# A change to a kernel

A Trainium2 kernel in raw Bass. Each change is traced through the code before it is run; then its result is given, and at the end why.

## The inputs

From the reference program:

~~~python
kernel_name = 'mk_early_fusion_embed_d1_tok_img1024_r4_407cf3'
~~~

The reference program's inputs, by name, type and shape:

~~~text
x: float32 [8, 1, 256, 256]
x_txt: int32 [8, 128]
L0_tok_vector_field: float32 [256, 256, 2]
L0_tok_nabla_w: float32 [2, 1, 3, 3]
L0_tok_div_w: float32 [1, 2, 3, 3]
L0_txt_emb: float32 [8000, 256]
L0_txt_Wq: float32 [4, 256, 256]
L0_txt_Wk: float32 [4, 256, 256]
L0_txt_Wv: float32 [4, 256, 256]
L0_txt_Wc: float32 [4, 256, 256]
L0_txt_W1: float32 [4, 256, 1024]
L0_txt_b1: float32 [4, 1024]
L0_txt_W2: float32 [4, 1024, 256]
L0_txt_b2: float32 [4, 256]
L0_txt_g1: float32 [4, 256]
L0_txt_be1: float32 [4, 256]
L0_txt_g2: float32 [4, 256]
L0_txt_be2: float32 [4, 256]
L0_attn_sink_bias: float32 []
L0_attn_Wq: float32 [256, 256]
L0_attn_bq: float32 [256]
L0_attn_Wk: float32 [64, 256]
L0_attn_bk: float32 [64]
L0_attn_Wv: float32 [64, 256]
L0_attn_bv: float32 [64]
L0_attn_Wo: float32 [256, 256]
L0_attn_bo: float32 [256]
L0_ffn_W_fc: float32 [1024, 256]
L0_ffn_W_proj: float32 [256, 1024]
~~~

## The kernel

This version passes the check below. Parts that the changes do not touch are left out, as marked.

~~~python
from contextlib import ExitStack
import concourse.bass as bass
from concourse import mybir
F32 = mybir.dt.float32
BF16 = mybir.dt.bfloat16
I32 = mybir.dt.int32
U32 = mybir.dt.uint32
ALU = mybir.AluOpType
ACT = mybir.ActivationFunctionType
AX = mybir.AxisListType
P = 128
B, IMG = 8, 256
D, KC = 256, 2
SEQ = 128
VOCAB = 8000
LAYERS, TH, TKD, M = 4, 16, 16, 1024
MC = M // P
TOK = IMG + SEQ
TT = TOK // P
WIN, FH, FKV, HD = 64, 8, 2, 32
EPS = 1e-5
ITERS = 10
PAIRS = B // 2
RPP = IMG // 64
SLOTS = 2 * ITERS
HALF = 8
MASKED = -65536.0
STEPS = 5
SCALE_T = float(TKD) ** -0.5
SCALE_F = float(HD) ** -0.5
ORDER = [("A", 0), ("A", 1), ("F", 0), ("A", 2), ("F", 1), ("A", 3), ("F", 2), ("F", 3)]
SLOTS_IN = {"A": 3, "F": 2}
def build(nc, d, out):
    with ExitStack() as ctx:
        def sb(name, shape, dt=F32):
            return ctx.enter_context(nc.sbuf_tensor(name, shape, dt))
        def ps(name, shape, dt=F32):
            return ctx.enter_context(nc.psum_tensor(name, shape, dt))
        def sem(name):
            return ctx.enter_context(nc.semaphore(name))
        filtered = nc.dram_tensor("filtered", (2, B, IMG, IMG), F32, kind="Internal").ap()
        ident = sb("ident", [P, P])
        ident_h = sb("ident_h", [P, P], BF16)
        up_shift = sb("up_shift", [P, P])
        down_shift = sb("down_shift", [P, P])
        edge = sb("edge", [1, P])
        ones = sb("ones", [P, 4 * P])
        mask = sb("mask", [P, 2, 4, P], BF16)
        head_mask = sb("head_mask", [P, HALF])
        ones_pad = sb("ones_pad", [P, 2, 2 * TKD])
        pow_half = sb("pow_half", [P, 4])
        row_mask = sb("row_mask", [P, 4])
        bq_m = sb("bq_m", [P, KC, 4])
        eps_c = sb("eps_c", [P, 4])
        pe = sb("pe", [P, D])
        taps = sb("taps", [P, 36])
        taps_std = sb("taps_std", [P, 36])
        taps_diff = sb("taps_diff", [P, 36])
        general_f = sb("general_f", [P, 1])
        general = sb("general", [P, 1], I32)
        tokens = sb("tokens", [P, B], I32)
        tok_f = sb("tok_f", [P, B])
        tok_neg = sb("tok_neg", [P, B])
        tok_idx = sb("tok_idx", [P, B], U32)
        h = sb("h", [P, B, D])
        w_attn = sb("w_attn", [P, KC, 4 * D])
        w1 = sb("w1", [P, KC, M])
        w2 = sb("w2", [P, MC, D])
        vecs = sb("vecs", [P, 5, D])
        b1 = sb("b1", [P, MC])
        hT = sb("hT", [P, KC, D])
        qT = sb("qT", [P, KC, D])
        km_all = sb("km", [P, KC * 2 * HALF * P])
        km = km_all[:].rearrange("p (g t h k) -> p g t h k", g=KC, t=2, h=HALF)
        v = sb("v", [P, 2, TH, 2 * TKD])
        prob = sb("prob", [P, 2, HALF, P])
        probT = sb("probT", [P, HALF, P])
        neg_max = sb("neg_max", [P, 2, HALF])
        rden = sb("rden", [P, 2, KC, P])
        attnT = sb("attnT", [P, KC, D])
        hidT = sb("hidT", [P, MC, D])
        stats = sb("stats", [P, TT, 6])
        mv = sb("mv", [P, TT, 2])
        var_eps = sb("var_eps", [P, TT])
        rstd = sb("rstd", [P, TT])
        o_all = sb("o_all", [P, PAIRS, RPP, IMG])
        vf = sb("vf", [P, 2, RPP, IMG])
        vq = sb("vq", [P, 2, RPP, IMG])
        u = sb("u", [P, RPP, IMG + 1])
        f3 = sb("f3", [P, 3, RPP, IMG])
        fa, fb, q_st = f3[:, 0], f3[:, 1], f3[:, 2]
        p1 = sb("p1", [P, RPP, IMG])
        p0 = sb("p0", [P, RPP, IMG + 1])
        f_out = sb("f_out", [P, RPP, IMG])
        wq_f = sb("wq_f", [P, KC, D])
        wk_f = sb("wk_f", [P, KC, FKV, P])
        wv_f = sb("wv_f", [P, KC, FKV * HD])
# ... lines 98 to 120 left out
        qz = f3[:, :, :, :].rearrange("p a r c -> p (a r c)")[:, 0:4 * KC * TOK].rearrange("p (r c t) -> p r c t", r=4, c=KC)
        spare = vf[:, :, :, :].rearrange("p a r c -> p (a r c)")
        spare2 = vq[:, :, :, :].rearrange("p a r c -> p (a r c)")
        mem = spare[:, 0:TT * D]
        mem_t = spare[:, TT * D:2 * TT * D]
        spikes = spare2[:, 0:TT * D]
        def ringed(t):
            return t[:, 0:4 * (IMG + 2)].rearrange("p (r c) -> p r c", r=4)
        gen_u = ringed(x[:].rearrange("p a t n -> p (a t n)"))
        gen_p = [ringed(xn2[:].rearrange("p a t n -> p (a t n)")), ringed(prob[:].rearrange("p a h k -> p (a h k)"))]
# ... lines 131 to 135 left out
        probT_flat = probT[:].rearrange("p h k -> p (h k)")
        gen_o, gen_w = rows2(probT_flat[:, 0:512]), rows2(probT_flat[:, 512:1024])
        halo = ps("halo", [P, 2, IMG])
        ps_s = [ps(f"ps_s{i}", [P, HALF, P]) for i in range(2)]
        ps_t = ps("ps_t", [P, 2, 512])
        ps_m = ps("ps_m", [P, 512])
        s_flat = [t[:, :, :].rearrange("p h k -> p (h k)") for t in ps_s]
        quad = [s_flat[0][:, 0:512], s_flat[0][:, 512:1024], s_flat[1][:, 0:512], s_flat[1][:, 512:1024]]
        sums = [ps_m, quad[0]]
        t_flat = ps_t[:, :, :].rearrange("p a n -> p (a n)")
        t_heads = t_flat.rearrange("p (h k) -> p h k", h=HALF)
        halo_flat = halo[:, :, :].rearrange("p a n -> p (a n)")
        names = [
            "l_vec", "l_attn", "l_w1", "l_w2", "l_bc", "l_tok", "l_img", "l_fus", "st_img", "st_out", "g_emb",
            "l_taps",
            "c_pool", "c_scaled", "c_idx", "c_general",
            "pe_hT", "pe_q", "pe_k", "pe_v", "pe_s", "pe_pT", "pe_o", "pe_wc", "pe_ff1", "pe_ff2",
            "act_hT", "act_q", "act_k", "act_v", "act_exp", "act_pT", "act_ff1",
            "dve_max", "dve_attn", "dve_wc", "dve_ln1", "dve_ff2", "h_ready", "dve_stat", "pool_rstd", "pool_eps",
            "pe_halo", "act_tanh", "act_img", "dve_flux", "dve_div",
            "f_xt", "f_xnT_ps", "f_xnT", "f_q_ps", "f_q", "f_k_ps", "f_k", "f_v_ps", "f_v", "f_s", "f_max", "f_exp", "f_sink",
            "f_pT_ps", "f_pT", "f_o", "f_attn", "f_oT_ps", "f_oT", "f_y_ps", "f_y", "f_xn", "f_xn2", "f_xn2T_ps", "f_xn2T",
            "f_h_ps", "f_relu", "f_sq", "f_z_ps", "f_z", "f_out", "f_stat", "f_rstd", "f_eps",
            "chain",
            "gen_vf_in", "gen_free", "gen_o_in", "gen_tanh", "gen_u_done", "gen_halo_u", "gen_flux", "gen_halo_p", "gen_div",
            "gen_out", "gen_st", "gen_zero",
        ]
        s = {n: sem(n) for n in names}
        l_x = [sem(f"l_x{j}") for j in range(2)]
        block = ctx.enter_context(nc.Block())
        @block.sync
        def _(sp):
            sp.dma_start(taps[:, 0:18], d["nabla_w"].partition_broadcast(P)).then_inc(s["l_taps"], 16)
            sp.dma_start(taps[:, 18:36], d["div_w"].partition_broadcast(P)).then_inc(s["l_taps"], 16)
            sp.dma_start(tokens[:], d["tokens"]).then_inc(s["l_tok"], 16)
            sp.dma_start(pe[:], d["pe"]).then_inc(s["l_tok"], 16)
            for img in range(2):
                for comp in range(2):
                    sp.dma_start(vf[64 * img:64 * img + 64, comp], d["vf"][comp].rearrange("(p r) c -> p r c", r=RPP)).then_inc(s["l_img"], 16)
            for pair in range(PAIRS):
                sp.dma_start(o_all[:, pair], d["o"][2 * pair:2 * pair + 2].rearrange("b (p r) c -> (b p) r c", r=RPP)).then_inc(s["l_img"], 16)
            sp.dma_start(w_attn[:], d["w_attn"][0]).then_inc(s["l_attn"], 16)
            sp.dma_start(b1[:], d["b1"][0]).then_inc(s["l_bc"], 16)
# ... lines 179 to 186 left out
            which = sp.value_load(general[0:1, 0:1], min_val=0, max_val=1)
            with sp.If(which > 0):
                for k in range(2):
                    sp.dma_start(gen_vf[k], d["vf"][k].rearrange("(p r) c -> p r c", r=2)).then_inc(s["gen_vf_in"], 16)
                def ring_rows(t, done):
                    sp.dma_start(t[1:P, 0], t[0:P - 1, 2]).then_inc(done, 16)
                    sp.dma_start(t[0:P - 1, 3], t[1:P, 1]).then_inc(done, 16)
                with sp.Fori(0, B) as b:
                    sp.wait_ge(s["gen_free"], b + 1)
                    sp.dma_start(gen_o, d["o"][bass.ds(b, 1)].rearrange("b (p r) c -> p (b r) c", r=2)).then_inc(s["gen_o_in"], 16)
                    with sp.Fori(0, ITERS) as it:
                        sp.wait_ge(s["gen_u_done"], (ITERS + 1) * b + it + 2)
                        ring_rows(gen_u, s["gen_halo_u"])
                        sp.wait_ge(s["gen_flux"], ITERS * b + it + 1)
                        for k in range(2):
                            ring_rows(gen_p[k], s["gen_halo_p"])
# ... lines 203 to 205 left out
            def store_pair(l):
                sp.wait_ge(s["act_img"], l + 1)
                dst = filtered[0].rearrange("(a b) (p r) c -> a (b p) r c", b=2, r=RPP)
                dst = dst[l] if isinstance(l, int) else dst[bass.ds(l, 1)].rearrange("a p r c -> p (a r) c")
                sp.dma_start(dst, f_out[:]).then_inc(s["st_img"], 16)
            with sp.Fori(0, LAYERS - 1) as l:
# ... lines 212 to 216 left out
                sp.dma_start(w2[:], d["w2"][bass.ds(l + 1, 1)].rearrange("a p c n -> p (a c) n")).then_inc(s["l_w2"], 16)
                sp.wait_ge(s["h_ready"], 4 * l + 8)
                sp.dma_start(vecs[:], d["vecs"][bass.ds(l + 1, 1)].partition_broadcast(P).rearrange("p a v n -> p (a v) n")).then_inc(s["l_vec"], 16)
                sp.wait_ge(s["act_ff1"], 16 * l + 16)
                sp.dma_start(b1[:], d["b1"][bass.ds(l + 1, 1)].rearrange("a p m -> p (a m)")).then_inc(s["l_bc"], 16)
                store_pair(l)
            store_pair(LAYERS - 1)
            sp.wait_ge(s["st_img"], 16 * PAIRS + 16)
            out_v = out.rearrange("b (t p) n -> b p t n", p=P)
            def load_x(b, j):
                src = filtered[bass.ds(which, 1), bass.ds(b, 1)].rearrange("w b (t p) c -> p (w b t) c", p=P)
                sp.dma_start(x[:, j, 0:2], src).then_inc(l_x[j], 16)
            def store(b, j):
                sp.wait_ge(s["f_out"], b + 1)
                sp.dma_start(out_v[bass.ds(b, 1)].rearrange("b p t n -> p (b t) n"), x[:, j]).then_inc(s["st_out"], 16)
            for j in range(2):
                load_x(j, j)
            with sp.Fori(0, B // 2 - 1) as g:
                for j in range(2):
                    store(2 * g + j, j)
# ... lines 237 to 243 left out
        def _(pool):
            c = 0
            def const(ins):
                nonlocal c
                ins.then_inc(s["c_pool"], 1)
                c += 1
                pool.wait_ge(s["c_pool"], c)
            const(pool.memset(ones[:], 1.0))
            const(pool.memset(mask[:], 0.0))
            const(pool.affine_select(out=ident[:], in_=ones[:, 0:P], compare_op=ALU.is_equal, fill=0.0, base=0, pattern=[[-1, P]], channel_multiplier=1))
            const(pool.tensor_copy(ident_h[:], ident[:]))
            const(pool.affine_select(out=up_shift[:], in_=ones[:, 0:P], compare_op=ALU.is_equal, fill=0.0, base=-1, pattern=[[-1, P]], channel_multiplier=1))
            const(pool.affine_select(out=down_shift[:], in_=ones[:, 0:P], compare_op=ALU.is_equal, fill=0.0, base=1, pattern=[[-1, P]], channel_multiplier=1))
            const(pool.memset(up_shift[:, 63:64], 0.0))
            const(pool.memset(down_shift[:, 64:65], 0.0))
            const(pool.memset(edge[:], 0.0))
            const(pool.memset(edge[:, 63:64], -1.0))
            const(pool.memset(edge[:, 127:128], -1.0))
            const(pool.memset(pow_half[:], -0.5))
            const(pool.memset(eps_c[:], EPS))
            for first in range(2):
                for half in range(2):
                    m = mask[64 * half:64 * half + 64, first]
                    const(pool.affine_select(out=m, in_=m, compare_op=ALU.is_gt, fill=MASKED, base=0, pattern=[[0, 4], [1, P]], channel_multiplier=-1))
                    const(pool.affine_select(out=m, in_=m, compare_op=ALU.is_ge, fill=MASKED, base=WIN, pattern=[[0, 4], [-1, P]], channel_multiplier=1))
                    if first and half == 0:
                        const(pool.affine_select(out=m, in_=m, compare_op=ALU.is_ge, fill=MASKED, base=-WIN, pattern=[[0, 4], [1, P]], channel_multiplier=0))
            const(pool.memset(v_f[:, :, :, HD:], 1.0))
            const(pool.memset(v[:], 0.0))
            const(pool.memset(ones_pad[:], 0.0))
            for o in range(2):
                const(pool.memset(ones_pad[:, o, TKD * o:TKD * o + TKD], 1.0))
            for t in (xnT[:, :, 0:WIN], kT_f[:, :, 0:WIN], p0[:, :, 0:1]):
                const(pool.memset(t, 0.0))
            const(pool.memset(u[:, :, IMG:], -1.0))
            pool.wait_ge(s["c_idx"], 1)
            for b in range(B):
                pool.indirect_dma_start(h[:, b, :], None, d["emb"], bass.IndirectOffsetOnAxis(ap=tok_idx[:, b:b + 1], axis=0)).then_inc(s["g_emb"], 16)
            with pool.Fori(0, 2 * LAYERS * PAIRS) as n:
                pool.wait_ge(s["dve_stat"], n + 1)
                pool.tensor_tensor(var_eps[:, 0:2], mv[:, 0:2, 1], eps_c[:, 0:2], ALU.add).then_inc(s["pool_eps"], 1)
                pool.wait_ge(s["pool_eps"], n + 1)
                pool.tensor_tensor(rstd[:, 0:2], var_eps[:, 0:2], pow_half[:, 0:2], ALU.pow).then_inc(s["pool_rstd"], 1)
            with pool.Fori(0, 2 * B) as n:
                pool.wait_ge(s["f_stat"], n + 1)
                pool.tensor_tensor(var_eps[:], mv[:, :, 1], eps_c[:, 0:TT], ALU.add).then_inc(s["f_eps"], 1)
                pool.wait_ge(s["f_eps"], n + 1)
                pool.tensor_tensor(rstd[:], var_eps[:], pow_half[:, 0:TT], ALU.pow).then_inc(s["f_rstd"], 1)
        N_CONST = 13 + 9 + 5 + 3 + 1
        @block.tensor
        def _(pe_):
            mm, tr = pe_.matmul, pe_.transpose
            def filter_slot(l, k):
                if k % 2 == 0:
                    pe_.wait_ge(s["act_tanh"], ITERS * l + k // 2 + 1)
                    mm(halo[:, 0], up_shift[:], u[:, 0, 0:IMG], start=True, stop=False)
                    mm(halo[:, 0], edge[:], ones[0:1, 0:IMG], start=False, stop=True).then_inc(s["pe_halo"], 1)
                else:
                    pe_.wait_ge(s["dve_flux"], ITERS * l + k // 2 + 1)
                    mm(halo[:, 1], down_shift[:], p1[:, RPP - 1], start=True, stop=True).then_inc(s["pe_halo"], 1)
            def turn_h(l, place, bank):
                what, i = ORDER[place]
                pe_.wait_ge(s["h_ready"] if what == "A" else s["dve_ln1"], 4 * l + i + 1)
                for t in range(2):
                    for c in range(KC):
                        last = tr(bank[:, D * c + P * t:D * c + P * t + P], h[:, 2 * i + t, P * c:P * c + P], ident[:])
                last.then_inc(s["pe_hT"], 1)
            def scores(l, i, n):
                t, g = n // 2, n % 2
                if n == 0:
                    pe_.wait_ge(s["act_q"], 4 * l + i + 1)
                if n == 1:
                    pe_.wait_ge(s["act_v"], 4 * l + i + 1)
                if n < 2:
                    pe_.wait_ge(s["act_k"], 8 * l + 2 * i + g + 1)
                for half in range(2):
                    last = mm(ps_s[g][:, 4 * half:4 * half + 4].rearrange("p h k -> p (h k)"), qT[:, g, P * t:P * t + P],
                              km[:, g, t, 4 * half:4 * half + 4].rearrange("p h k -> p (h k)"), start=True, stop=True)
                last.then_inc(s["pe_s"], 1)
            def turn_probs(l, i, n, done):
                pe_.wait_ge(s["act_exp"], 16 * l + 4 * i + n + 1)
                if n == 0:
                    pe_.wait_ge(s["dve_ff2"], 4 * l + done + 1)
                    pe_.wait_ge(s["dve_wc"], 4 * l + i + 1)
                for hh in range(HALF):
                    last = tr(t_heads[:, hh], prob[:, n % 2, hh], ident[:])
                last.then_inc(s["pe_pT"], 1)
            def attend(l, i, n):
                t, g = n // 2, n % 2
                pe_.wait_ge(s["act_pT"], 16 * l + 4 * i + n + 1)
                for den in range(2):
                    for o in range(2):
                        for j in range(4):
                            hh = 2 * j + o
                            w = ones_pad[:, o] if den else v[:, t, HALF * g + hh]
                            last = mm(sums[t][32 * j:32 * j + 32, D * den + P * g:D * den + P * g + P], w, probT[:, hh],
                                      start=(o == 0), stop=(o == 1), skip_group_check=True)
                if g == 1:
                    last.then_inc(s["pe_o"], 1)
            def project(dst, w, m):
                for c in range(KC):
                    last = mm(dst, w_attn[:, c, D * w + P * m:D * w + P * m + P], hT[:, c], start=(c == 0), stop=(c == KC - 1))
                return last
            def ff1(l, i, ms):
                for m in ms:
                    for c in range(KC):
                        last = mm(quad[(m // 2 + 1) % 4][:, D * (m % 2):D * (m % 2) + D], w1[:, c, P * m:P * m + P], hT[:, c], start=(c == 0), stop=(c == KC - 1))
                    if m % 2:
                        last.then_inc(s["pe_ff1"], 1)
# ... lines 353 to 365 left out
            def part_a(l, i, place, done, slot, after_f):
                if place == 0 or after_f:
                    head(l, place)
                if after_f:
                    filter_slot(l, slot)
                project(quad[3][:, 0:D], 1, 1).then_inc(s["pe_k"], 1)
                for t in range(2):
                    for c in range(KC):
                        last = mm(quad[0][:, D * t:D * t + D], hT[:, c, P * t:P * t + P], w_attn[:, c, 2 * D:3 * D], start=(c == 0), stop=(c == KC - 1))
                last.then_inc(s["pe_v"], 1)
                pe_.wait_ge(s["act_v"], 4 * l + i + 1)
                scores(l, i, 0)
                scores(l, i, 1)
                filter_slot(l, slot + 1)
                turn_probs(l, i, 0, done)
                scores(l, i, 2)
                attend(l, i, 0)
                turn_probs(l, i, 1, done)
                scores(l, i, 3)
                filter_slot(l, slot + 2)
                attend(l, i, 1)
                turn_probs(l, i, 2, done)
                attend(l, i, 2)
                turn_probs(l, i, 3, done)
                turn_h(l, place + 1, quad[3])
                attend(l, i, 3)
                filter_slot(l, slot + 3)
                head(l, place + 1)
                pe_.wait_ge(s["dve_attn"], 8 * l + 2 * i + 2)
                for t in range(2):
                    for c in range(KC):
                        last = mm(ps_t[:, 1, D * t:D * t + D], attnT[:, c, P * t:P * t + P], w_attn[:, c, 3 * D:4 * D], start=(c == 0), stop=(c == KC - 1))
                last.then_inc(s["pe_wc"], 1)
            def part_f(l, i, place, slot, after_f):
                if after_f:
                    head(l, place)
                    filter_slot(l, slot)
                ff1(l, i, range(4, MC))
                filter_slot(l, slot + 1)
                if place + 1 < len(ORDER):
                    turn_h(l, place + 1, ps_m)
                if i == 0:
                    pe_.wait_ge(s["l_w2"], 16 * l + 16)
                pe_.wait_ge(s["dve_ff2"], 4 * l + i + 1)
                for t in range(2):
                    for m in range(MC):
                        if t == 0 and m % 2 == 0:
                            pe_.wait_ge(s["act_ff1"], 16 * l + 4 * i + m // 2 + 1)
                        last = mm(ps_t[:, 0, D * t:D * t + D], hidT[:, m, P * t:P * t + P], w2[:, m], start=(m == 0), stop=(m == MC - 1))
                last.then_inc(s["pe_ff2"], 1)
            pe_.wait_ge(s["c_pool"], N_CONST)
            with pe_.Fori(0, LAYERS) as l:
                turn_h(l, 0, ps_m)
# ... lines 419 to 499 left out
            def fuse_f(n, j):
# ... lines 501 to 514 left out
                for t in range(TT):
                    for m in range(MC):
                        if t == 0:
                            pe_.wait_ge(s["f_sq"], MC * n + m + 1)
                        if t == 0 and m == 0 and j == 1:
                            pe_.wait_ge(s["f_z"], n + 1)
                        last = mm(t_flat[:, D * t:D * t + D], hid_f[:, m, P * t:P * t + P], w_pr[:, m], start=(m == 0), stop=(m == MC - 1))
                last.then_inc(s["f_z_ps"], 1)
            pe_.wait_ge(s["l_fus"], 16 * 11)
            with pe_.Fori(0, B // 2) as g:
                for j in range(2):
                    fuse_a(2 * g + j, j)
# ... lines 527 to 529 left out
        def _(act):
            A = act.activation
            pending = []
            def flush():
                while pending:
                    pending.pop(0)()
            def filter_slot(l, k):
                if k % 2 == 0:
                    return
                def later():
                    act.wait_ge(s["dve_div"], ITERS * l + k // 2 + 1)
                    if k < SLOTS - 1:
                        A(u[:, :, 0:IMG], fa, ACT.Tanh).then_inc(s["act_tanh"], 1)
                    else:
                        act.wait_ge(s["st_img"], 16 * l + 16)
                        A(f_out[:], fa, ACT.Copy, scale=2.0).then_inc(s["act_img"], 1)
                pending.append(later)
            def exps(l, i, n):
                act.wait_ge(s["dve_max"], 16 * l + 4 * i + n + 1)
                for hh in range(HALF):
                    last = A(prob[:, n % 2, hh], ps_s[n % 2][:, hh], ACT.Exp, bias=neg_max[:, n % 2, hh:hh + 1])
                last.then_inc(s["act_exp"], 1)
            def probs_out(l, i, n):
                act.wait_ge(s["pe_pT"], 16 * l + 4 * i + n + 1)
                A(probT[:].rearrange("p h k -> p (h k)"), t_flat, ACT.Copy).then_inc(s["act_pT"], 1)
            def h_out(l, place, bank):
                act.wait_ge(s["pe_hT"], 8 * l + place + 1)
                A(hT[:].rearrange("p c n -> p (c n)"), bank, ACT.Copy).then_inc(s["act_hT"], 1)
            def keys_out(l, i, g):
                act.wait_ge(s["pe_k"], 8 * l + 2 * i + g + 1)
                for hh in range(HALF):
                    last = A(km[:, g, :, hh], quad[2 + g][:, 0:D].rearrange("p (t k) -> p t k", t=2), ACT.Copy, scale=head_mask[:, hh:hh + 1])
                last.then_inc(s["act_k"], 1)
            def part_a(l, i, place, slot):
                n = 4 * l + i + 1
                keys_out(l, i, 0)
                act.wait_ge(s["pe_q"], n)
                A(qT[:].rearrange("p c n -> p (c n)"), quad[1], ACT.Copy, scale=SCALE_T).then_inc(s["act_q"], 1)
                flush()
                act.wait_ge(s["pe_v"], n)
                for t in range(2):
                    src = quad[0][:, D * t:D * t + D].rearrange("p (j o k) -> p j o k", o=2, k=TKD)
                    dst = v[:, t].rearrange("p (j o) k -> p j o k", o=2)
                    for o in range(2):
                        last = A(dst[:, :, o, TKD * o:TKD * o + TKD], src[:, :, o], ACT.Copy)
                last.then_inc(s["act_v"], 1)
                keys_out(l, i, 1)
                filter_slot(l, slot)
                flush()
                exps(l, i, 0)
                exps(l, i, 1)
                probs_out(l, i, 0)
                filter_slot(l, slot + 1)
                flush()
                exps(l, i, 2)
                probs_out(l, i, 1)
                exps(l, i, 3)
                probs_out(l, i, 2)
                probs_out(l, i, 3)
                h_out(l, place + 1, quad[3])
                filter_slot(l, slot + 2)
                flush()
            def part_f(l, i, place, slot):
                act.wait_ge(s["l_bc"], 16 * l + 16)
                for m in range(MC):
                    if m == 4:
                        flush()
                    if m % 2 == 0:
                        act.wait_ge(s["pe_ff1"], 16 * l + 4 * i + m // 2 + 1)
                    last = A(hidT[:, m], quad[(m // 2 + 1) % 4][:, D * (m % 2):D * (m % 2) + D], ACT.Relu, bias=b1[:, m:m + 1])
                    if m % 2:
                        last.then_inc(s["act_ff1"], 1)
                filter_slot(l, slot)
                flush()
                if place + 1 < len(ORDER):
                    h_out(l, place + 1, ps_m[:])
                filter_slot(l, slot + 1)
            act.wait_ge(s["c_general"], 1)
            with act.If(act.value_load(general[0:1, 0:1], min_val=0, max_val=1) > 0):
                own = gen_u[:, 1:3, 1:IMG + 1]
                def sigmoid(src, count):
                    act.wait_ge(s["gen_u_done"], count)
                    A(own, src, ACT.Tanh).then_inc(s["gen_tanh"], 1)
                    act.wait_ge(s["gen_tanh"], count)
                    A(own, own, ACT.Copy, scale=0.5, bias=0.5).then_inc(s["gen_u_done"], 1)
                act.wait_ge(s["gen_zero"], 1)
                with act.Fori(0, B) as b:
                    act.wait_ge(s["gen_o_in"], 16 * b + 16)
                    sigmoid(gen_o, (ITERS + 1) * b + 1)
                    with act.Fori(0, ITERS) as it:
                        act.wait_ge(s["gen_div"], ITERS * b + it + 1)
                        sigmoid(gen_w, (ITERS + 1) * b + it + 2)
                act.wait_ge(s["gen_out"], B)
                act.wait_ge(s["gen_st"], 16 * B)
            act.wait_ge(s["c_pool"], N_CONST)
            act.wait_ge(s["l_img"], 16 * 8)
            act.wait_ge(s["c_scaled"], 3)
            with act.Fori(0, LAYERS) as l:
                A(u[:, :, 0:IMG], o_all[:, bass.ds(l, 1)].rearrange("p a r c -> p (a r) c"), ACT.Tanh).then_inc(s["act_tanh"], 1)
                h_out(l, 0, ps_m[:])
                slot = 0
                for place, (what, i) in enumerate(ORDER):
                    (part_a if what == "A" else part_f)(l, i, place, slot)
                    slot += SLOTS_IN[what]
                flush()
            def tile_exps(n, t):
                act.wait_ge(s["f_max"], TT * n + t + 1)
                for hh in range(FH):
                    last = A(prob[:, t % 2, hh], ps_s[t % 2][:, hh], ACT.Exp, bias=neg_max[:, t % 2, hh:hh + 1])
                last.then_inc(s["f_exp"], 1)
                A(sink_e[:, t % 2], neg_max[:, t % 2], ACT.Exp, bias=sink[:]).then_inc(s["f_sink"], 1)
            def tile_probs(n, t):
                act.wait_ge(s["f_pT_ps"], TT * n + t + 1)
                A(probT[:].rearrange("p h k -> p (h k)"), t_flat, ACT.Copy).then_inc(s["f_pT"], 1)
            def halves(dst, n_sem, n, done):
                act.wait_ge(n_sem, n + 1)
                A(dst[0], ps_m[:, 0:TOK], ACT.Copy)
                A(dst[1], halo_flat[:, 0:TOK], ACT.Copy).then_inc(done, 1)
            def fuse_a(n, j):
                halves([xnT[:, c, WIN:] for c in range(KC)], s["f_xnT_ps"], n, s["f_xnT"])
# ... lines 650 to 665 left out
            def fuse_f(n):
                halves([xn2T[:, c] for c in range(KC)], s["f_xn2T_ps"], n, s["f_xn2T"])
                for m in range(MC):
                    act.wait_ge(s["f_h_ps"], MC * n + m + 1)
                    A(hid_f[:, m], quad[m % 4][:, 0:TOK], ACT.Relu).then_inc(s["f_relu"], 1)
# ... lines 671 to 676 left out
        def _(dve):
            chain = [0]
            def tick(ins):
                chain[0] += 1
                ins.then_inc(s["chain"], 1)
                return chain[0]
            def link(ins):
                dve.wait_ge(s["chain"], tick(ins))
            def restart():
                dve.wait_ge(s["chain"], chain[0])
                dve.sem_clear(s["chain"])
                chain[0] = 0
# ... lines 689 to 696 left out
            link(ts(tok_neg[:], tok_f[:], 0.0, float(VOCAB), ALU.is_lt, ALU.mult))
            tt(tok_idx[:], tok_f[:], tok_neg[:], ALU.add).then_inc(s["c_idx"], 1)
            link(dve.memset(taps_std[:], 0.0))
            for at, val in ((4, -1.0), (7, 1.0), (13, -1.0), (14, 1.0), (19, -1.0), (22, 1.0), (30, -1.0), (31, 1.0)):
# ... lines 701 to 707 left out
            with dve.If(dve.value_load(general[0:1, 0:1], min_val=0, max_val=1) > 0):
                def taps9(dst, src, at, more):
                    for k in range(9):
                        view = src[:, k // 3:k // 3 + 2, k % 3:k % 3 + IMG]
                        if k == 0 and not more:
                            link(ts(dst, view, taps[:, at:at + 1], None, ALU.mult))
                        else:
                            link(stt(dst, view, taps[:, at + k:at + k + 1], dst, ALU.mult, ALU.add))
                dve.sem_inc(s["gen_free"], 1)
                dve.sem_inc(s["gen_u_done"], 1)
                for t in (*gen_p, gen_u):
                    last = dve.memset(t, 0.0)
                    tick(last) if t is not gen_u else last.then_inc(s["gen_zero"], 1)
                dve.wait_ge(s["gen_zero"], 1)
                dve.wait_ge(s["gen_vf_in"], 32)
                restart()
                with dve.Fori(0, B) as b:
                    dve.wait_ge(s["gen_o_in"], 16 * b + 16)
                    link(dve.memset(gen_q, 0.0))
                    restart()
                    with dve.Fori(0, ITERS) as it:
                        n = ITERS * b + it + 1
                        dve.wait_ge(s["gen_halo_u"], 32 * n)
                        for k in range(2):
                            taps9(gen_g[k], gen_u, 9 * k, False)
                            link(tt(gen_g[k], gen_g[k], gen_vf[k], ALU.mult))
                        link(tt(gen_g[0], gen_g[0], gen_g[1], ALU.add))
                        link(stt(gen_q, gen_g[0], -0.5, gen_q, ALU.mult, ALU.add))
                        link(ts(gen_q, gen_q, 0.0, None, ALU.max))
                        tick(tt(gen_p[0][:, 1:3, 1:IMG + 1], gen_q, gen_vf[0], ALU.mult))
                        tt(gen_p[1][:, 1:3, 1:IMG + 1], gen_q, gen_vf[1], ALU.mult).then_inc(s["gen_flux"], 1)
                        dve.wait_ge(s["gen_halo_p"], 64 * n)
                        taps9(gen_t, gen_p[0], 18, False)
                        taps9(gen_t, gen_p[1], 27, True)
                        tt(gen_w, gen_o, gen_t, ALU.subtract).then_inc(s["gen_div"], 1)
                        restart()
                    dve.wait_ge(s["gen_u_done"], (ITERS + 1) * (b + 1) + 1)
                    ts(gen_w, gen_w, 2.0, None, ALU.mult).then_inc(s["gen_out"], 1)
                    dve.wait_ge(s["gen_st"], 16 * b + 16)
                    dve.sem_inc(s["gen_free"], 1)
            dve.wait_ge(s["l_img"], 16 * 8)
            link(ts(vq[:], vf[:], 0.25, None, ALU.mult))
            dve.wait_ge(s["c_pool"], N_CONST)
            for hh in range(HALF):
                tick(dve.tensor_reduce(head_mask[:, hh:hh + 1], ident[:, TKD * hh:TKD * hh + TKD], AX.X, ALU.add))
            for r in range(4):
                tick(dve.tensor_reduce(row_mask[:, r:r + 1], ident[:, 32 * r:32 * r + 32], AX.X, ALU.add))
            dve.wait_ge(s["chain"], chain[0])
            ts(row_mask[:], row_mask[:], SCALE_F, None, ALU.mult).then_inc(s["c_scaled"], 1)
            dve.wait_ge(s["c_scaled"], 1)
            dve.wait_ge(s["l_fus"], 16 * 11)
            for m in range(KC):
                ts(bq_m[:, m], row_mask[:], bq_f[:, m:m + 1], None, ALU.mult).then_inc(s["c_scaled"], 1)
            dve.wait_ge(s["g_emb"], 16 * B)
            tt(h[:], h[:], pe[:].unsqueeze(1).to_broadcast([P, B, D]), ALU.add).then_inc(s["h_ready"], 4)
            dve.wait_ge(s["h_ready"], 4)
            def flux(l, k):
                dve.wait_ge(s["pe_halo"], SLOTS * l + k + 1)
                tt(fa[:, 0:RPP - 1], u[:, 1:RPP, 0:IMG], u[:, 0:RPP - 1, 0:IMG], ALU.subtract)
                ta = tick(tt(fa[:, RPP - 1], halo[:, 0], u[:, RPP - 1, 0:IMG], ALU.subtract))
                tb = tick(tt(fb, u[:, :, 1:], u[:, :, 0:IMG], ALU.subtract))
                dve.wait_ge(s["chain"], ta)
                tick(tt(fa, fa, vq[:, 0], ALU.mult))
                dve.wait_ge(s["chain"], tb)
                link(tt(fb, fb, vq[:, 1], ALU.mult))
                link(tt(fa, fa, fb, ALU.add))
                link(stt(q_st, q_st, 0.0, fa, ALU.max, ALU.subtract))
                stt(p1[:], q_st, 0.0, vf[:, 0], ALU.max, ALU.mult).then_inc(s["dve_flux"], 1)
                link(stt(p0[:, :, 1:], q_st, 0.0, vf[:, 1], ALU.max, ALU.mult))
            def divergence(l, k):
                dve.wait_ge(s["dve_flux"], ITERS * l + k // 2 + 1)
                dve.wait_ge(s["pe_halo"], SLOTS * l + k + 1)
                tick(tt(fa[:, 1:RPP], p1[:, 1:RPP], p1[:, 0:RPP - 1], ALU.subtract))
                link(tt(fa[:, 0], p1[:, 0], halo[:, 1], ALU.subtract))
                link(tt(fa, fa, p0[:, :, 1:], ALU.add))
                link(tt(fa, fa, p0[:, :, 0:IMG], ALU.subtract))
                tt(fa, o_all[:, bass.ds(l, 1)].rearrange("p a r c -> p (a r) c"), fa, ALU.subtract).then_inc(s["dve_div"], 1)
            def filter_slot(l, k):
                if k % 2 == 0:
                    flux(l, k)
                else:
                    divergence(l, k)
            def head_max(l, i, n):
                dve.wait_ge(s["pe_s"], 16 * l + 4 * i + n + 1)
                link(dve.tensor_reduce(rmax[:, n % 2], ps_s[n % 2][:], AX.X, ALU.max))
                ts(neg_max[:, n % 2], rmax[:, n % 2], -1.0, None, ALU.mult).then_inc(s["dve_max"], 1)
            def normalise(l, i, t):
                dve.wait_ge(s["pe_o"], 8 * l + 2 * i + t + 1)
                nums, dens = (sums[t][:, D * k:D * k + D].rearrange("p (c n) -> p c n", c=KC) for k in range(2))
                link(dve.reciprocal(rden[:, t], dens))
                tt(attnT[:, :, P * t:P * t + P], nums, rden[:, t], ALU.mult).then_inc(s["dve_attn"], 1)
            def moments(src, n, done):
                for t in range(n):
                    tick(dve.bn_stats(stats[:, t], src[:, t]))
                dve.wait_ge(s["chain"], chain[0])
                for t in range(n):
                    last = dve.bn_aggr(mv[:, t], stats[:, t])
                    tick(last) if t < n - 1 else last.then_inc(done, 1)
            def text_residual(n, i, ps_in, add, freed):
                hp = h[:, 2 * i:2 * i + 2]
                wide = lambda r: vecs[:, r].unsqueeze(1).to_broadcast([P, 2, D])
                tt(hp, ps_in.rearrange("p (t n) -> p t n", t=2), hp, ALU.add).then_inc(freed, 1)
                dve.wait_ge(freed, n + 1)
                if add is not None:
                    link(tt(hp, hp, wide(add), ALU.add))
                return hp, wide
            def norm_start(l, what, i, order):
                n = 4 * l + i + 1
                if what == "A":
                    dve.wait_ge(s["pe_wc"], n)
                    hp, wide = text_residual(n, i, ps_t[:, 1], None, s["dve_wc"])
                else:
                    dve.wait_ge(s["pe_ff2"], n)
                    dve.wait_ge(s["dve_ln1"], n)
                    dve.wait_ge(s["l_vec"], 16 * l + 16)
                    hp, wide = text_residual(n, i, ps_t[:, 0], 2, s["dve_ff2"])
                moments(hp, 2, s["dve_stat"])
                def norm_end():
                    dve.wait_ge(s["dve_stat"], 8 * l + order)
                    dve.wait_ge(s["pool_rstd"], 8 * l + order)
                    for t in range(2):
                        tick(ts(hp[:, t], hp[:, t], mv[:, t, 0:1], rstd[:, t:t + 1], ALU.subtract, ALU.mult))
                    dve.wait_ge(s["chain"], chain[0])
                    gain, bias, done = (0, 1, s["dve_ln1"]) if what == "A" else (3, 4, s["h_ready"])
                    dve.wait_ge(s["l_vec"], 16 * l + 16)
                    link(tt(hp, hp, wide(gain), ALU.mult))
                    tt(hp, hp, wide(bias), ALU.add).then_inc(done, 1)
                return norm_end
            restart()
            with dve.Fori(0, LAYERS) as l:
                link(dve.memset(q_st, 0.0))
                slot = 0
                norm_end = None
                for place, (what, i) in enumerate(ORDER):
                    before, i_before = ORDER[place - 1] if place else (None, None)
                    filter_slot(l, slot)
# ... lines 844 to 865 left out
                restart()
            def joined_norm(n, src, dst, count, done):
                moments(src, TT, s["f_stat"])
                dve.wait_ge(s["f_stat"], count)
                dve.wait_ge(s["f_rstd"], count)
                for t in range(TT):
                    last = ts(dst[:, t], src[:, t], mv[:, t, 0:1], rstd[:, t:t + 1], ALU.subtract, ALU.mult)
                    tick(last) if t < TT - 1 else last.then_inc(done, 1)
            def tile_max(n, t):
                dve.wait_ge(s["f_s"], TT * n + t + 1)
                link(dve.tensor_reduce(rmax[:, t % 2], ps_s[t % 2][:], AX.X, ALU.max))
                ts(neg_max[:, t % 2], rmax[:, t % 2], sink[:], -1.0, ALU.max, ALU.mult).then_inc(s["f_max"], 1)
            def tile_normalise(n, t):
                dve.wait_ge(s["f_o"], TT * n + t + 1)
                dve.wait_ge(s["f_sink"], TT * n + t + 1)
                o = ps_m[:, 0:33 * FH].rearrange("p (h k) -> p h k", h=FH)
                link(tt(den[:].unsqueeze(2), o[:, :, HD:], sink_e[:, t % 2].unsqueeze(2), ALU.add))
                link(dve.reciprocal(rden_f[:], den[:]))
                tt(attn_f[:, t].rearrange("p (h k) -> p h k", h=FH), o[:, :, 0:HD], rden_f[:].unsqueeze(2).to_broadcast([P, FH, HD]), ALU.mult).then_inc(s["f_attn"], 1)
            def fuse_a(g, n, j):
                dve.wait_ge(l_x[j], 16 * g + 16)
                dve.wait_ge(s["st_out"], 32 * g + 16)
                ts(x[:, j, 2], h[:, bass.ds(n, 1)].rearrange("p a n -> p (a n)"), 1.0, None, ALU.mult).then_inc(s["f_xt"], 1)
                dve.wait_ge(s["f_xt"], n + 1)
                joined_norm(n, x[:, j], xn, 4 * g + 2 * j + 1, s["f_xn"])
                dve.wait_ge(s["f_v_ps"], n + 1)
                tt(v_f[:, :, :, 0:HD], ps_t[:, 0, 0:64 * 2 * TT].rearrange("p (w j k) -> p w j k", w=2 * TT, j=FKV),
                   bv_f[:].rearrange("p (j k) -> p j k", j=FKV).unsqueeze(1).to_broadcast([P, 2 * TT, FKV, HD]), ALU.add).then_inc(s["f_v"], 1)
                tile_max(n, 0)
                tile_max(n, 1)
# ... lines 896 to 900 left out
                xj = x[:, j]
                tt(xj, t_flat[:, 0:TT * D].rearrange("p (t n) -> p t n", t=TT), xj, ALU.add).then_inc(s["f_y"], 1)
                dve.wait_ge(s["f_y"], n + 2)
                link(tt(xj, xj, bo_f[:].unsqueeze(1).to_broadcast([P, TT, D]), ALU.add))
                joined_norm(n, xj, xn2[:, j], 4 * g + 2 * j + 2, s["f_xn2"])
            def fuse_f(n, j):
                for m in range(MC):
                    dve.wait_ge(s["f_relu"], MC * n + m + 1)
                    tt(hid_f[:, m], hid_f[:, m], hid_f[:, m], ALU.mult).then_inc(s["f_sq"], 1)
                dve.wait_ge(s["f_z_ps"], n + 1)
                y = t_flat[:, 0:TT * D]
# ... lines 912 to 915 left out
                for step in range(1, STEPS):
# ... lines 917 to 923 left out
                    link(stt(spikes, mem, 1.0, spikes, ALU.is_gt, ALU.add))
                stt(xj, spikes, 1.0 / STEPS, xj, ALU.mult, ALU.add).then_inc(s["f_out"], 1)
            with dve.Fori(0, B // 2) as g:
                for j in range(2):
# ... lines 928 to 931 left out
def kernel(**inputs):
# ... lines 933 to 936 left out
    I = {k: np.asarray(v) for k, v in inputs.items()}
    def chunks(w):
        return np.ascontiguousarray(np.swapaxes(w.reshape(*w.shape[:-2], -1, P, w.shape[-1]), -3, -2))
# ... lines 940 to 946 left out
    arrays = {
# ... lines 948 to 966 left out
        "bk_f": np.tile(a["bk"].reshape(FKV, HD), (1, 4)).T,
# ... lines 968 to 973 left out
    for name, arr in arrays.items():
        arr = np.ascontiguousarray(arr)
        feeds["in_" + name] = arr
        d[name] = nc.dram_tensor("in_" + name, arr.shape, _mybir.dt.from_np(arr.dtype), kind="ExternalInput").ap()
    out = nc.dram_tensor("out", (B, TOK, D), F32, kind="ExternalOutput").ap()
# ... lines 979 to 982 left out
~~~

## The check

Each version is built for the chip and then run in the instruction-level simulator with its race detector on. The run must end, and the outputs must be finite and agree with the reference within bounds. A version can fail by a data race, a semaphore race, a deadlock, NaN or inf, wrong values, a read of memory that it has not written, or a refusal by the build. The simulator fills memory that was never written with NaN and refuses most reads of bytes that still belong to an earlier tile. The race detector takes semaphore waits and drains, with what follows from them, as order. Queue order serves between TensorE's matmuls and transposes, except in the row-tile case below; on another engine it does not order a compute instruction's write after an earlier compute instruction's read, whatever the distance. It also counts as data races, when nothing orders them, two engines on one PSUM bank and 32-partition quadrant, reads included; two matmuls from different row tiles of one tiling mode into one bank and quadrant; and two Pool instructions in which different Q7 cores both read or both write the same 16 partitions, the cores being counted from each operand's start partition. A wait on an engine's compute instruction covers its earlier compute instructions. Most reads of SBUF or PSUM bytes last written under another tensor's name are refused, padding included.

## Change 1, to the kernel above

~~~diff
--- before.py
+++ after.py
@@ -51,6 +51,7 @@
         pow_half = sb("pow_half", [P, 4])
         row_mask = sb("row_mask", [P, 4])
         bq_m = sb("bq_m", [P, KC, 4])
+        neg_one = sb("neg_one", [P, KC])
         eps_c = sb("eps_c", [P, 4])
         pe = sb("pe", [P, D])
         taps = sb("taps", [P, 36])
@@ -76,6 +77,7 @@
         prob = sb("prob", [P, 2, HALF, P])
         probT = sb("probT", [P, HALF, P])
         neg_max = sb("neg_max", [P, 2, HALF])
+        den_t = sb("den_t", [P, 2, KC, P])
         rden = sb("rden", [P, 2, KC, P])
         attnT = sb("attnT", [P, KC, D])
         hidT = sb("hidT", [P, MC, D])
@@ -151,7 +153,7 @@
             "c_pool", "c_scaled", "c_idx", "c_general",
             "pe_hT", "pe_q", "pe_k", "pe_v", "pe_s", "pe_pT", "pe_o", "pe_wc", "pe_ff1", "pe_ff2",
             "act_hT", "act_q", "act_k", "act_v", "act_exp", "act_pT", "act_ff1",
-            "dve_max", "dve_attn", "dve_wc", "dve_ln1", "dve_ff2", "h_ready", "dve_stat", "pool_rstd", "pool_eps",
+            "dve_max", "dve_attn", "dve_wc", "dve_ln1", "dve_ff2", "h_ready", "dve_stat", "pool_rstd", "pool_eps", "act_den", "pool_rden",
             "pe_halo", "act_tanh", "act_img", "dve_flux", "dve_div",
             "f_xt", "f_xnT_ps", "f_xnT", "f_q_ps", "f_q", "f_k_ps", "f_k", "f_v_ps", "f_v", "f_s", "f_max", "f_exp", "f_sink",
             "f_pT_ps", "f_pT", "f_o", "f_attn", "f_oT_ps", "f_oT", "f_y_ps", "f_y", "f_xn", "f_xn2", "f_xn2T_ps", "f_xn2T",
@@ -260,6 +262,7 @@
             const(pool.memset(edge[:, 63:64], -1.0))
             const(pool.memset(edge[:, 127:128], -1.0))
             const(pool.memset(pow_half[:], -0.5))
+            const(pool.memset(neg_one[:], -1.0))
             const(pool.memset(eps_c[:], EPS))
             for first in range(2):
                 for half in range(2):
@@ -279,17 +282,27 @@
             pool.wait_ge(s["c_idx"], 1)
             for b in range(B):
                 pool.indirect_dma_start(h[:, b, :], None, d["emb"], bass.IndirectOffsetOnAxis(ap=tok_idx[:, b:b + 1], axis=0)).then_inc(s["g_emb"], 16)
-            with pool.Fori(0, 2 * LAYERS * PAIRS) as n:
-                pool.wait_ge(s["dve_stat"], n + 1)
+            def rstd_of_pair(count):
+                pool.wait_ge(s["dve_stat"], count)
                 pool.tensor_tensor(var_eps[:, 0:2], mv[:, 0:2, 1], eps_c[:, 0:2], ALU.add).then_inc(s["pool_eps"], 1)
-                pool.wait_ge(s["pool_eps"], n + 1)
+                pool.wait_ge(s["pool_eps"], count)
                 pool.tensor_tensor(rstd[:, 0:2], var_eps[:, 0:2], pow_half[:, 0:2], ALU.pow).then_inc(s["pool_rstd"], 1)
+            with pool.Fori(0, LAYERS) as l:
+                for place, (what, i) in enumerate(ORDER):
+                    if place and ORDER[place - 1][0] == "A":
+                        rstd_of_pair(8 * l + place)
+                    if what == "A":
+                        for t in range(2):
+                            pool.wait_ge(s["act_den"], 8 * l + 2 * i + t + 1)
+                            pool.tensor_tensor(rden[:, t], den_t[:, t], neg_one[:].unsqueeze(2).to_broadcast([P, KC, P]), ALU.pow).then_inc(s["pool_rden"], 1)
+                    else:
+                        rstd_of_pair(8 * l + place + 1)
             with pool.Fori(0, 2 * B) as n:
                 pool.wait_ge(s["f_stat"], n + 1)
                 pool.tensor_tensor(var_eps[:], mv[:, :, 1], eps_c[:, 0:TT], ALU.add).then_inc(s["f_eps"], 1)
                 pool.wait_ge(s["f_eps"], n + 1)
                 pool.tensor_tensor(rstd[:], var_eps[:], pow_half[:, 0:TT], ALU.pow).then_inc(s["f_rstd"], 1)
-        N_CONST = 13 + 9 + 5 + 3 + 1
+        N_CONST = 14 + 9 + 5 + 3 + 1
         @block.tensor
         def _(pe_):
             mm, tr = pe_.matmul, pe_.transpose
@@ -560,6 +573,9 @@
                 for hh in range(HALF):
                     last = A(km[:, g, :, hh], quad[2 + g][:, 0:D].rearrange("p (t k) -> p t k", t=2), ACT.Copy, scale=head_mask[:, hh:hh + 1])
                 last.then_inc(s["act_k"], 1)
+            def den_out(l, i, t):
+                act.wait_ge(s["pe_o"], 8 * l + 2 * i + t + 1)
+                A(den_t[:, t].rearrange("p c n -> p (c n)"), sums[t][:, D:2 * D], ACT.Copy).then_inc(s["act_den"], 1)
             def part_a(l, i, place, slot):
                 n = 4 * l + i + 1
                 keys_out(l, i, 0)
@@ -584,9 +600,11 @@
                 exps(l, i, 2)
                 probs_out(l, i, 1)
                 exps(l, i, 3)
+                den_out(l, i, 0)
                 probs_out(l, i, 2)
                 probs_out(l, i, 3)
                 h_out(l, place + 1, quad[3])
+                den_out(l, i, 1)
                 filter_slot(l, slot + 2)
                 flush()
             def part_f(l, i, place, slot):
@@ -761,6 +779,7 @@
             dve.wait_ge(s["g_emb"], 16 * B)
             tt(h[:], h[:], pe[:].unsqueeze(1).to_broadcast([P, B, D]), ALU.add).then_inc(s["h_ready"], 4)
             dve.wait_ge(s["h_ready"], 4)
+            p0_done = [0]
             def flux(l, k):
                 dve.wait_ge(s["pe_halo"], SLOTS * l + k + 1)
                 tt(fa[:, 0:RPP - 1], u[:, 1:RPP, 0:IMG], u[:, 0:RPP - 1, 0:IMG], ALU.subtract)
@@ -773,14 +792,15 @@
                 link(tt(fa, fa, fb, ALU.add))
                 link(stt(q_st, q_st, 0.0, fa, ALU.max, ALU.subtract))
                 stt(p1[:], q_st, 0.0, vf[:, 0], ALU.max, ALU.mult).then_inc(s["dve_flux"], 1)
-                link(stt(p0[:, :, 1:], q_st, 0.0, vf[:, 1], ALU.max, ALU.mult))
+                p0_done[0] = tick(stt(p0[:, :, 1:], q_st, 0.0, vf[:, 1], ALU.max, ALU.mult))
+                dve.wait_ge(s["dve_flux"], ITERS * l + k // 2 + 1)
             def divergence(l, k):
-                dve.wait_ge(s["dve_flux"], ITERS * l + k // 2 + 1)
+                tick(tt(fa[:, 1:RPP], p1[:, 1:RPP], p1[:, 0:RPP - 1], ALU.subtract))
+                dve.wait_ge(s["chain"], p0_done[0])
+                tick(tt(fb, p0[:, :, 1:], p0[:, :, 0:IMG], ALU.subtract))
                 dve.wait_ge(s["pe_halo"], SLOTS * l + k + 1)
-                tick(tt(fa[:, 1:RPP], p1[:, 1:RPP], p1[:, 0:RPP - 1], ALU.subtract))
-                link(tt(fa[:, 0], p1[:, 0], halo[:, 1], ALU.subtract))
-                link(tt(fa, fa, p0[:, :, 1:], ALU.add))
-                link(tt(fa, fa, p0[:, :, 0:IMG], ALU.subtract))
+                tick(tt(fa[:, 0], p1[:, 0], halo[:, 1], ALU.subtract))
+                link(tt(fa, fa, fb, ALU.add))
                 tt(fa, o_all[:, bass.ds(l, 1)].rearrange("p a r c -> p (a r) c"), fa, ALU.subtract).then_inc(s["dve_div"], 1)
             def filter_slot(l, k):
                 if k % 2 == 0:
@@ -792,9 +812,8 @@
                 link(dve.tensor_reduce(rmax[:, n % 2], ps_s[n % 2][:], AX.X, ALU.max))
                 ts(neg_max[:, n % 2], rmax[:, n % 2], -1.0, None, ALU.mult).then_inc(s["dve_max"], 1)
             def normalise(l, i, t):
-                dve.wait_ge(s["pe_o"], 8 * l + 2 * i + t + 1)
-                nums, dens = (sums[t][:, D * k:D * k + D].rearrange("p (c n) -> p c n", c=KC) for k in range(2))
-                link(dve.reciprocal(rden[:, t], dens))
+                dve.wait_ge(s["pool_rden"], 8 * l + 2 * i + t + 1)
+                nums = sums[t][:, 0:D].rearrange("p (c n) -> p c n", c=KC)
                 tt(attnT[:, :, P * t:P * t + P], nums, rden[:, t], ALU.mult).then_inc(s["dve_attn"], 1)
             def moments(src, n, done):
                 for t in range(n):
~~~

### Trace

1. Hunks in order.
- `neg_one` [P, 2] is added: 8 B per partition. `den_t` [P, 2, 2, 128] is added: 2048 B per partition.
- Semaphores `act_den` and `pool_rden` are added.
- Pool: one more `const(pool.memset(neg_one...))`. The flat loop over 32 rstd jobs becomes a layer loop that interleaves rstd jobs with `rden` pow jobs. `N_CONST` goes from 13 to 14 in its first term.
- ACT: `den_out` copies columns 256..511 of `sums[t]` (`ps_m`, `quad[0]`) to `den_t`. It is called after `exps(l, i, 3)` and after `h_out`.
- DVE flux: the last op is ticked instead of linked, and the `dve_flux` wait moves here. Divergence is reordered and uses `fb` for the p0 difference.
- DVE normalise: the `pe_o` wait and reciprocal go; a `pool_rden` wait comes.

2. Constants. The first group is ones, mask, ident, ident_h, up_shift, down_shift, two column memsets, three edge memsets, pow_half, neg_one, eps_c: 14. The mask loop gives 4 × 2 + 1 = 9. The rest are 5, 3 and 1. `const` waits on each, so Pool's own later read of `neg_one` follows its write. Agrees.

3. Space and semaphores. Growth is about 2 KiB in SBUF. The lines declaring further tensors are left out, so no total can be formed. The semaphore list comes to about 98 with `l_x`, under the 256 on the core, of which some are reserved.

4. Operand legality. Pool reads `den_t[:, t]` [P, 2, 128] and `neg_one` broadcast to [P, 2, 128], and writes `rden[:, t]` of that shape, all SBUF. The Trainium skill's PSUM page bars Pool from PSUM, and the ACT copy to SBUF meets that. `ALU.pow` with a per-element exponent is already the form of the rstd op. All operands start at partition 0, so core k always handles the same 16 partitions. ACT reads 256 fp32 columns of one bank and writes 256 fp32.

5. Values. Is every denominator positive? For each j, `ones_pad[:, 0]` and `ones_pad[:, 1]` fill columns 0..15 and 16..31, summed over o = 0, 1, so all 128 rows get a sum of probabilities. The largest is exp(0) = 1, so the base is at least about 1, and x to the power -1 is finite and equals the reciprocal up to rounding.

6. Does DVE still see finished numerators without `pe_o`? `last.then_inc(s["pe_o"], 1)` fires at g == 1. ACT waits `8 * l + 2 * i + t + 1`, Pool waits the same count on `act_den`, DVE the same on `pool_rden`. First trip: 1, 2; l=0, i=3: 7, 8; l=3, i=3: 31, 32. Increments are two per A part, 8 per layer. The chain PE → ACT → Pool → DVE carries the order, and it also puts ACT's read of the bank before DVE's read of it.

7. Bank conflicts. `ps_m` after pe_o for t=0: attend 2 and 3 write `quad[0]`, turn_h in part_a writes `quad[3]`. Later printed writes of `ps_m` come after PE's `pe_.wait_ge(s["dve_attn"], 8 * l + 2 * i + 2)`, which covers both DVE reads and, through the chain, both ACT reads. `quad[0]` after attend 3: the printed writers are ff1 with m = 6, 7 and the v projection, both after that wait. `head` is partly left out and runs before the wait; the ACT read lies inside the window where DVE formerly read the same bank. Closed by the `dve_attn` wait as far as printed.

8. Reuse of `den_t` and `rden`. Can ACT overwrite `den_t[:, 0]` of i=1 while Pool reads i=0? Pool's read precedes `pool_rden`, then `dve_attn`, then PE's wait, then attend of i=1, then `pe_o`, then ACT. Same path for Pool overwriting `rden` after DVE's read, and for `attnT` after PE's projection read. Ordered.

9. ACT order and deadlock. `den_out(l, i, 0)` waits for attend 1; the next `probs_out(l, i, 2)` waits for turn_probs 2, which PE issues after attend 1 anyway. The needed `act_pT` for n=1 is already issued. `den_out(l, i, 1)` needs attend 3; PE issues it straight after `turn_h`, whose result `h_out` just awaited, and `act_pT` for n=3 is issued. PE's next slot after attend 3 is behind the increment. No cycle.

10. Pool order. Layer 0: place 0 dens; place 1 rstd 1, dens; place 2 rstd 2, 3; place 3 dens; place 4 rstd 4, 5; place 5 dens; place 6 rstd 6, 7; place 7 rstd 8. Counts are 1..8 in sequence, so `pool_eps` matches; layer 3 ends at 32.

11. Could Pool sit on an rstd while DVE waits for a den? At place 1 Pool wants `dve_stat` 1 first. The DVE loop is left out, but PE's turn_probs with n == 0 waits `dve_wc` and `dve_ff2`, incremented in `text_residual` directly before `moments`. `text_residual` waits `freed, n + 1` with n = 4l+i+1, so the semaphore starts one ahead and 4l+i+1 means all earlier A residuals. DVE therefore starts the previous A norm before attend. For F, `done` comes from left-out lines; the transposes overwrite `ps_t[:, 0]`, which the F residual reads, so it must count the preceding F.

12. Conversely, could DVE's norm_end or PE's `turn_h` need a later rstd? Place 1's turn_h needs `dve_ln1` 1, thus rstd 1, given at place 1 before dens. Place 3 needs A1's norm, rstd 2 at place 2. Place 6 needs A3's, rstd 6 there after place 5's dens. No circle.

13. Flux and divergence. p1 is written with `dve_flux`; flux now ends by waiting for that count, k//2 being equal for k and k+1. Thus `fa[:, 1:RPP]` reads a finished p1. p0 is written by the ticked op; `dve.wait_ge(s["chain"], p0_done[0])` precedes the `fb` op. The earlier read of `fb` was linked. `fa` was last read by the linked q_st op, and ACT's tanh read precedes via `act_tanh` and flux's `pe_halo`. `fa[:, 0]` and `fa[:, 1:RPP]` are disjoint, and the link on `fa + fb` waits for all of them.

14. Writes after reads. The next p0 and q_st writes follow divergence's chain waits. The unlinked p0 op reads q_st; the next q_st write or layer memset follows p0_done. The halo read still follows `pe_halo`. The sum p1 difference + p0 difference is unchanged algebraically.

15. Clearing. The printed `restart()` waits for the total before `sem_clear`, and p0_done is at most that total. Removing normalise's link leaves its counts consistent; `rmax` reuse is ordered through `dve_max`, exps and `pe_s`.

16. Forecast: no fault found. The riskiest new access is ACT's read of `sums[t]` beside PE, closed by PE's `dve_attn` wait through `pool_rden`. Residual risk lies in the unseen DVE order and in SBUF space. A pass is expected.

Verdict before the run: it passes the check (chance of passing: 84 in 100).

### Result

The version failed with a data race.

~~~text
RaceCondition: Single-core race (core 0)
READ(f3) without proper synchronization with prior op WRITE(f3) which is DVE instruction #48, but this READ is only synchronized with DVE instructions through #46.
Prior Instruction I-2916 : DVE TensorTensor out=[dt.float32@f3_set+256:[[3072, 128], [1, 768]]] in=[dt.float32@p1_set+256:[[1024, 128], [1, 768]], dt.float32@p1_set:[[1024, 128], [1, 768]]] op=AluOpType.subtract  update:S[chain]++1
Current Instruction I-2923 : DVE TensorTensor out=[dt.float32@f3_set:[[3072, 128], [1, 1024]]] in=[dt.float32@f3_set:[[3072, 128], [1, 1024]], dt.float32@f3_set+1024:[[3072, 128], [1, 1024]]] op=AluOpType.add  update:S[chain]++1
~~~

## Trying a fix

The message says that `tt(fa, fa, fb, ALU.add)` reads f3 where `fa[:, 1:RPP]`, DVE write #48, is not covered; the reader is synchronized through #46 only. `link(ins)` evaluates `tick(ins)` first, so it issues its own instruction and waits afterwards. The sum's link thus protects the op behind it, not its own inputs. Change 1 turned the `link` on `tt(fa[:, 0], p1[:, 0], halo[:, 1], ...)` into `tick`. The `p0_done[0]` wait stops before the first difference, and the halo wait follows another engine. So the sum has no wait on either `fa` difference or on `fb`. A repair needs one DVE wait before the sum. Linking the `fa[:, 0]` op waits for the total count and covers all three writes. No other printed line of the change has this slip.

~~~diff
--- before.py
+++ after.py
@@ -800,5 +800,5 @@
                 tick(tt(fb, p0[:, :, 1:], p0[:, :, 0:IMG], ALU.subtract))
                 dve.wait_ge(s["pe_halo"], SLOTS * l + k + 1)
-                tick(tt(fa[:, 0], p1[:, 0], halo[:, 1], ALU.subtract))
+                link(tt(fa[:, 0], p1[:, 0], halo[:, 1], ALU.subtract))
                 link(tt(fa, fa, fb, ALU.add))
                 tt(fa, o_all[:, bass.ds(l, 1)].rearrange("p a r c -> p (a r) c"), fa, ALU.subtract).then_inc(s["dve_div"], 1)
~~~

The link waits for the chain count that includes the first `fa` difference, `fb` and `fa[:, 0]`, so the sum reads finished data. The tick count is unchanged and the wait names only increments already issued, so neither a new count nor a deadlock arises. What remains is a second fault hidden behind the first, in the ACT and Pool denominator path or in the left-out DVE order; the printed waits order that path. Chance of passing: 88 in 100.

The patched version passed the check.

The run confirms that the restored `link` closes the reported race and that no second fault lay behind it in the check; the patched version was not run on a chip. The patch cures the fault. It gives up only the change's removal of that wait: the `fb` op still stands before the `pe_halo` wait, and the denominator path is kept. The printed lines show no other place to mend.

## Why change 1 failed

The rule comes from the code and the message: a `chain` wait covers the ticks that its count includes and the DVE compute instructions before them, not later ones, and a DVE read of an earlier DVE write needs a wait that covers that write, or an explicit drain, before it. Before the change, the `link` on `fa[:, 0]` supplied it: its wait also covered the ticked `fa[:, 1:RPP]`.

On a chip the harm is unclear. The Trainium skill's VectorE page says the DRAIN does not make a same-engine read-after-write safe, but that one intervening DVE op removed the staleness it measured. The reported pair has two between. `fa[:, 0]` directly precedes the add, which reads its tail only after about 256 elements; not run.

The trace in hindsight. Step 13 went wrong: "the link on `fa + fb` waits for all of them." It took `link` to wait before its instruction. The printed `dve.wait_ge(s["chain"], tick(ins))` shows the opposite: `ins` is an argument already issued.

Listing the waits between the three ticked writes and the add would have shown only `p0_done[0]` and `pe_halo`. The diff also showed the line whose `link` became a `tick`.

Step 13 rightly found `fa[:, 0]` and `fa[:, 1:RPP]` disjoint, but for the read that follows it relied on the add's own `link` alone.

Step 16 then placed the greatest risk at ACT's `sums[t]` read. The message does not name that read, and the patched version passed with it unchanged. Step 7 also listed too few printed writers of `quad[0]`: `scores` with an even n writes it as well. The next such write comes after the `dve_attn` wait, so the omission hid no fault.

To carry over. When a change turns a `link` into a `tick`, find the next reader of each unawaited result and the wait issued before that reader. A helper that issues first and waits afterwards does not protect its own inputs.
